# Per-batch adapter product, up-projection, one-expert LoRA and residual add

A Trainium2 kernel in raw Bass, and a series of changes to it. Each change is traced through the code, then its result is given.

For each batch the kernel multiplies `x` by the weight matrix chosen from `ids`, multiplies the result by `w_up`, adds one expert's low-rank term picked by a gate, and adds `x` back. The float32 operands of the two large products are split into a high part by the scalar engine and a low remainder by the vector engine, and the tensor engine computes three partial products of them in PSUM. Batches below `PLAIN` use the ordinary block product, and later batches use seven Strassen-Winograd products whose weight sums T1 to T4 are built once. Raw, staged and split tensors share bytes (`wide_raw` with `wide_lo`, `wide_stage` with `wide_hi`), so a split overwrites its source. Five engine programs run side by side and are ordered against one another only by counting semaphores such as `y_ready`, `t_ready`, `row_step` and `product_done`.

## The inputs

The reference program's inputs, by name, type and shape:

~~~text
x: float32 [8, 256, 1024]
itok_B_3_7: int32 [8]
L0_cond_weight: float32 [8, 1024, 1024]
L0_ffn_W_up: float32 [1024, 1024]
L0_ffn_gate_w: float32 [4, 1024]
L0_ffn_expert_bias: float32 [4]
L0_ffn_lora_A: float32 [4, 8, 1024]
L0_ffn_lora_B: float32 [4, 1024, 8]
~~~

## The kernel

This version passes the check below.

~~~python
from contextlib import ExitStack
import concourse.bass as bass
from concourse import mybir
P = 128
F32 = mybir.dt.float32
F32R = mybir.dt.float32r
ALU = mybir.AluOpType
AX_X = mybir.AxisListType.X
A11, S1, A12, A22, S2, S3, S4 = range(7)
A21 = S1
B11, B21, B22, T1, T2, T3, T4 = range(7)
B12 = T4
def build(nc, xT, x, ids, w, w_up, gl, lora_b, bias, out):
    B, S, H = x.shape
    KC = H // P
    OC = H // P
    T = S // P
    A = w.shape[0] // OC
    E = bias.shape[1]
    ER = lora_b.shape[0]
    R = ER // E
    GL = ER + E
    Q = OC // 2
    HALF = H // 2
    RAWS = 7
    RING = 4
    AHEAD = 3
    HALVES = 2
    HK = KC // HALVES
    QUARTERS = 4
    QK = KC // QUARTERS
    XQ = 4
    XK = KC // XQ
    XD = 2
    XS = KC // XD
    UNITS = 8
    PLAIN = 1
    QUART = HALF // 2
    GATED = (B11, B21, T2, T3)
    GATES = ((B11, 0), (B21, 1), (T2, 1), (T3, 2))
    THIN = (B22, T1, T4)
    PARTS = 7
    SUMS = 5
    STEPS = 9
    WARM = 18
    BLOCKS = B * OC
    assert T == 2 and 4 * ER == P and HALF == 512 and B >= 4 and 2 * GL <= P
    def splits_at(b, c):
        n = b * OC + c + AHEAD
        if c < OC - AHEAD or (b > PLAIN and c < OC - 1):
            return (n,) if n < BLOCKS else ()
        return ()
    def splits_after(b):
        done = [n for c in range(OC) for n in splits_at(b, c)]
        return range(done[-1] + 1, min((b + 1) * OC + AHEAD, BLOCKS))
    UNIT_AT = {(0, 5): 0, (0, 6): 1, (0, 7): 2}
    UNITS_AFTER = range(3, UNITS)
    parts_before = [4 * min(b, PLAIN) + PARTS * max(b - PLAIN, 0) for b in range(B + 1)]
    rows_before = [4 * min(b, PLAIN) + 11 * max(b - PLAIN, 0) for b in range(B + 1)]
    sums_before = [SUMS * max(b - PLAIN, 0) for b in range(B + 1)]
    gates_before = [2 * min(b, PLAIN) + 4 * max(b - PLAIN, 0) for b in range(B + 1)]
    products_before = [PARTS * max(b - PLAIN, 0) for b in range(B + 1)]
    with ExitStack() as ctx:
        spot = (nc.sbuf_base + 31) // 32 * 32
        def place(shape):
            nonlocal spot
            at, n = spot, 4
            for d in shape[1:]:
                n *= d
            spot += (n + 31) // 32 * 32
            assert spot <= nc.sbuf_top, (spot, nc.sbuf_top)
            return at
        def sb(name, shape, dt=F32):
            return nc.alloc_sbuf_tensor_at(name, shape, dt, offset=place(shape))
        def sb_over(first, second, shape):
            at = place(shape)
            return (nc.alloc_sbuf_tensor_at(first, shape, F32, offset=at),
                    nc.alloc_sbuf_tensor_at(second, shape, F32R, offset=at))
        w_raw, w_lo = sb_over("w_raw", "w_lo", [P, RAWS, KC * P])
        w_hi = sb("w_hi", [P, RING, KC * P], F32R)
        x_at = place([P, 2, KC, S])
        x_raw = nc.alloc_sbuf_tensor_at("x_raw", [P, 2, KC, S], F32, offset=x_at)
        x_hilo = nc.alloc_sbuf_tensor_at("x_hilo", [P, 2, KC, S], F32R, offset=x_at)
        wide_stage, wide_hi = sb_over("wide_stage", "wide_hi", [P, len(GATED), Q, HALF + GL])
        thin_stage, thin_hi = sb_over("thin_stage", "thin_hi", [P, len(THIN), Q, HALF])
        wide_raw, wide_lo = sb_over("wide_raw", "wide_lo", [P, len(GATED), Q, HALF + GL])
        thin_raw, thin_lo = sb_over("thin_raw", "thin_lo", [P, len(THIN), Q, HALF])
        y_at = place([P, PARTS, Q, 2, P])
        y_raw = nc.alloc_sbuf_tensor_at("y_raw", [P, PARTS, Q, 2, P], F32, offset=y_at)
        y_parts = nc.alloc_sbuf_tensor_at("y_parts", [P, PARTS, Q, 2, P], F32R, offset=y_at)
        y_slot = Q * 2 * P * 4
        gl_raw = nc.alloc_sbuf_tensor_at("gl_raw", [P, 3 * Q, GL], F32, offset=y_at + S2 * y_slot)
        lb_raw = nc.alloc_sbuf_tensor_at("lb_raw", [P, H], F32, offset=y_at + S3 * y_slot)
        warm_f = nc.alloc_sbuf_tensor_at("warm_f", [P, 2 * S], F32, offset=y_at + S4 * y_slot)
        warm = nc.alloc_sbuf_tensor_at("warm", [P, 2 * S], F32R, offset=y_at + S4 * y_slot)
        small = sb("small", [P, 2, S])
        rows = sb("rows", [P, T, H])
        lb_parts = sb("lb_parts", [P, H], F32R)
        bias_sb = sb("bias_sb", [P, E])
        rank = sb("rank", [P, E])
        eye_f, eye = sb_over("eye_f", "eye", [P, P])
        g_kept = sb("g_kept", [P, 2, GL])
        zg = sb("zg", [P, T, GL])
        lg = sb("lg", [P, T, E])
        lmax = sb("lmax", [P, T])
        top = sb("top", [P, T, E])
        score = sb("score", [P, T, E])
        smax = sb("smax", [P, T])
        pick = sb("pick", [P, T, E])
        zm = sb("zm", [P, T, ER])
        z_parts = sb("z_parts", [P, T, P], F32R)
        zT = sb("zT", [P, T, P], F32R)
        def bank(name):
            return ctx.enter_context(nc.psum_tensor(name, [P, 512], F32))
        ps_y = [bank(f"ps_y{i}") for i in range(2)]
        def banks(name):
            return ctx.enter_context(nc.psum_tensor(name, [P, 2, 512], F32))
        ps_u, ps_v, ps_p = (banks(f"ps_{n}") for n in ("u", "v", "p"))
        ps_plain = {(0, 0): ps_u, (0, 1): ps_p[:, 0, :], (1, 0): ps_v, (1, 1): ps_p[:, 1, :]}
        def out_cols(ps):
            return ps[:, :, 0:QUART]
        def gate_out(ps):
            return ps[:, 1, QUART:QUART + GL]
        def sem(name):
            return ctx.enter_context(nc.semaphore(name))
        x_raw_in = [sem(f"x_raw_in{d}") for d in range(XD)]
        w_raw_in = [sem(f"w_raw_in{s}") for s in range(RAWS)]
        up_raw_in = [sem(f"up_raw_in{u}") for u in range(UNITS)]
        stage_in = {q: sem(f"stage_in{q}") for q in (T1, T2, T3, T4)}
        rows_in = [sem(f"rows_in{t}") for t in range(T)]
        gl_in = sem("gl_in")
        lb_in = sem("lb_in")
        bias_in = sem("bias_in")
        warm_step = sem("warm_step")
        warm_ready = sem("warm_ready")
        x_hi_ready = sem("x_hi_ready")
        x_ready = sem("x_ready")
        w_hi_ready = sem("w_hi_ready")
        w_ready = sem("w_ready")
        block_done = sem("block_done")
        up_hi_ready = sem("up_hi_ready")
        up_ready = sem("up_ready")
        t_sum = sem("t_sum")
        t_hi_ready = sem("t_hi_ready")
        t_ready = sem("t_ready")
        gl_sum = sem("gl_sum")
        gl_hi_ready = sem("gl_hi_ready")
        gl_ready = sem("gl_ready")
        lb_hi_ready = sem("lb_hi_ready")
        lb_ready = sem("lb_ready")
        eye_step = sem("eye_step")
        eye_ready = sem("eye_ready")
        rank_ready = sem("rank_ready")
        y_small_ready = sem("y_small_ready")
        y_full_ready = sem("y_full_ready")
        y_sum = sem("y_sum")
        y_hi_ready = sem("y_hi_ready")
        y_ready = sem("y_ready")
        product_done = sem("product_done")
        g_step = sem("g_step")
        z_done = sem("z_done")
        z_step = sem("z_step")
        z_parts_ready = sem("z_parts_ready")
        zt_done = sem("zt_done")
        zt_ready = sem("zt_ready")
        out_done = sem("out_done")
        row_step = sem("row_step")
        stored = [sem(f"stored{t}") for t in range(T)]
        block = ctx.enter_context(nc.Block())
        def up_hi(q, ks, cols=slice(0, HALF)):
            return wide_hi[:, GATED.index(q), ks, cols] if q in GATED else thin_hi[:, THIN.index(q), ks, cols]
        def up_stage(q, ks):
            return (wide_stage[:, GATED.index(q), ks, 0:HALF] if q in GATED else thin_stage[:, THIN.index(q), ks, :])
        def up_lo(q, ks, cols=slice(0, HALF)):
            return wide_lo[:, GATED.index(q), ks, cols] if q in GATED else thin_lo[:, THIN.index(q), ks, cols]
        def up_raw(q, ks):
            return wide_raw[:, GATED.index(q), ks, 0:HALF] if q in GATED else thin_raw[:, THIN.index(q), ks, :]
        def gate_hi(q):
            return wide_hi[:, GATED.index(q), :, HALF:HALF + GL]
        def gate_lo(q):
            return wide_lo[:, GATED.index(q), :, HALF:HALF + GL]
        def quarter_of(u):
            r, j, h = u // 4, u // 2 % 2, u % 2
            return ((B11, B12), (B21, B22))[r][h], slice(2 * j, 2 * j + 2), (r, h, j)
        def pair(j):
            return slice(2 * j, 2 * j + 2)
        T_ORDER = (T3, T2, T1, T4)
        def t_count(q, j):
            return 2 * T_ORDER.index(q) + j + 1
        SUM_ORDER = ((T3, 0), (T3, 1), (T2, 0), (T2, 1), (T1, 0), (T1, 1), (T4, 0), (T4, 1))
        def t_sum_count(q, j):
            return SUM_ORDER.index((q, j)) + 1
        @block.sync
        def _(sp):
            def adapter(b):
                i = sp.value_load(ids[0:1, b:b + 1])
                i = i + (i < 0) * A
                i = i * (i > -1)
                i = i + (i > A - 1) * (A - 1 - i)
                return sp.snap(i, min_val=0, max_val=A - 1)
            def load_w(n, i):
                if n >= RAWS:
                    sp.wait_ge(block_done, n - RAWS + 1)
                sp.dma_start(w_raw[:, n % RAWS, :], w[bass.ds(i * OC + n % OC, 1), :, :].rearrange("a p n -> (a p) n")
                             ).then_inc(w_raw_in[n % RAWS], 16)
            def load_x(b):
                sp.wait_ge(block_done, b * OC)
                for d in range(XD):
                    ks = slice(d * XS, (d + 1) * XS)
                    sp.dma_start(x_raw[:, 1, ks, :], xT[b, :, ks, :]).then_inc(x_raw_in[d], 16)
            def load_unit(u):
                q, ks, (r, h, j) = quarter_of(u)
                sp.dma_start(up_raw(q, ks), w_up[r, h, j, :, :].rearrange("p (i n) -> p i n", i=2)
                             ).then_inc(up_raw_in[u], 16)
            def load_stage(q, r, h):
                for j in range(2):
                    sp.dma_start(up_stage(q, pair(j)), w_up[r, h, j, :, :].rearrange("p (i n) -> p i n", i=2)
                                 ).then_inc(stage_in[q], 16)
            def load_rows(b):
                for t in range(T):
                    if b > 0:
                        sp.wait_ge(stored[t], b * 16)
                    sp.dma_start(rows[:, t, :], x[b, t * P:(t + 1) * P, :]).then_inc(rows_in[t], 16)
            def store_rows(b, t, n):
                sp.wait_ge(row_step, rows_before[b] + n)
                sp.dma_start(out[b, t * P:(t + 1) * P, :], rows[:, t, :]).then_inc(stored[t], 16)
            def store_part(b, t, j, n):
                sp.wait_ge(row_step, rows_before[b] + n)
                part = slice(j * HALF, (j + 1) * HALF)
                sp.dma_start(out[b, t * P:(t + 1) * P, part], rows[:, t, part]).then_inc(stored[t], 16)
            def store_quarter(b, t, j, n):
                sp.wait_ge(row_step, rows_before[b] + n)
                part = slice(j * QUART, (j + 1) * QUART)
                sp.dma_start(out[b, t * P:(t + 1) * P, part], rows[:, t, part]).then_inc(stored[t], 16)
            def store_batch(b):
                if b < PLAIN:
                    store_rows(b, 0, 2)
                    store_rows(b, 1, 4)
                else:
                    store_rows(b, 1, 10)
                    store_rows(b, 0, 11)
            def load_blocks(first, stop, i):
                for n in range(first, min(stop, BLOCKS)):
                    if n % OC == 0:
                        i = adapter(n // OC)
                    load_w(n, i)
                return i
            i = adapter(0)
            i = load_blocks(0, 4, i)
            for n in range(4, OC):
                load_unit(n - 4)
                i = load_blocks(n, n + 1, i)
            sp.dma_start(gl_raw[:, 0:2 * Q, :], gl[:, :, :]).then_inc(gl_in, 16)
            for u in range(4, UNITS):
                load_unit(u)
            for k in range(4):
                sp.dma_start(lb_raw[k * ER:(k + 1) * ER, :], lora_b[:, :]).then_inc(lb_in, 16)
            sp.dma_start(bias_sb[:, :], bias[:, :]).then_inc(bias_in, 16)
            i = load_blocks(OC, OC + 2, i)
            load_stage(T3, 0, 1)
            load_stage(T1, 1, 1)
            i = load_blocks(OC + 2, OC + 3, i)
            load_x(1)
            load_stage(T2, 0, 0)
            i = load_blocks(OC + 3, OC + 4, i)
            load_rows(0)
            i = load_blocks(OC + 4, OC + RAWS, i)
            for b in range(1, B):
                if b == PLAIN:
                    sp.wait_ge(out_done, PLAIN * 4)
                    load_stage(T4, 1, 0)
                store_batch(b - 1)
                first = b * OC + RAWS
                i = load_blocks(first, first + 3, i)
                load_rows(b)
                i = load_blocks(first + 3, first + OC - 1, i)
                if b + 1 < B:
                    load_x(b + 1)
                i = load_blocks(first + OC - 1, first + OC, i)
            store_rows(B - 1, 1, 11)
            store_part(B - 1, 0, 0, 11)
            store_quarter(B - 1, 0, 2, 12)
            store_quarter(B - 1, 0, 3, 13)
            sp.wait_ge(stored[0], (B + 2) * 16)
            sp.wait_ge(stored[1], B * 16)
        @block.gpsimd
        def _(pool):
            pool.memset(eye_f[:, :], 0.0).then_inc(eye_step, 1)
            pool.wait_ge(eye_step, 1)
            pool.affine_select(out=eye_f[:, :], in_=eye_f[:, :], compare_op=ALU.not_equal, fill=1.0,
                               base=0, pattern=[[-1, P]], channel_multiplier=1).then_inc(eye_step, 1)
            for e in range(E):
                pool.memset(rank[:, e:e + 1], float(E - e)).then_inc(rank_ready, 1)
            pool.wait_ge(gl_in, 16)
            pool.tensor_tensor(gl_raw[:, 2 * Q:3 * Q, :], gl_raw[:, Q:2 * Q, :], gl_raw[:, 0:Q, :], ALU.subtract
                               ).then_inc(gl_sum, 1)
        @block.scalar
        def _(act):
            def x_hi(b, q):
                act.wait_ge(x_raw_in[q * XD // XQ], (b + 1) * 16)
                ks = slice(q * XK, (q + 1) * XK)
                act.copy(x_hilo[:, 0, ks, :], x_raw[:, 1, ks, :]).then_inc(x_hi_ready, 1)
            def first_w_hi(q):
                act.wait_ge(w_raw_in[0], 16)
                part = slice(q * QK * P, (q + 1) * QK * P)
                act.copy(w_hi[:, 0, part], w_raw[:, 0, part]).then_inc(w_hi_ready, 1)
            def w_hi_part(n):
                if n >= RING:
                    act.wait_ge(block_done, n - RING + 1)
                act.wait_ge(w_raw_in[n % RAWS], (n // RAWS + 1) * 16)
                for h in range(HALVES):
                    part = slice(h * HK * P, (h + 1) * HK * P)
                    act.copy(w_hi[:, n % RING, part], w_raw[:, n % RAWS, part]
                             ).then_inc(w_hi_ready, QUARTERS // HALVES)
            def unit_hi(u):
                q, ks, _ = quarter_of(u)
                act.wait_ge(up_raw_in[u], 16)
                act.copy(up_hi(q, ks), up_raw(q, ks)).then_inc(up_hi_ready, 1)
            def t_hi(q, j):
                act.wait_ge(t_sum, t_sum_count(q, j))
                act.copy(up_hi(q, pair(j)), up_raw(q, pair(j))).then_inc(t_hi_ready, 1)
            def y_small(b, c):
                act.wait_ge(block_done, b * OC + c + 1)
                act.copy(small[:, c % 2, :], ps_y[c % 2][:, S:2 * S]).then_inc(y_small_ready, 1)
            def y_hi_part(p):
                act.copy(y_parts[:, p, :, 0, :], y_raw[:, p, :, 1, :]).then_inc(y_hi_ready, 1)
            def z_back(b):
                for t in range(T):
                    act.wait_ge(zt_done, b * T + t + 1)
                    act.copy(zT[:, t, :], ps_y[t][:, 0:P]).then_inc(zt_ready, 1)
            def gate_high(n):
                q, m = GATES[n]
                act.copy(gate_hi(q), gl_raw[:, m * Q:(m + 1) * Q, :]).then_inc(gl_hi_ready, 1)
            def constants():
                act.wait_ge(gl_sum, 1)
                gate_high(2)
                gate_high(3)
                act.wait_ge(lb_in, 4 * 16)
                act.copy(lb_parts[:, :], lb_raw[:, :]).then_inc(lb_hi_ready, 1)
                act.wait_ge(eye_step, 2)
                act.copy(eye[:, :], eye_f[:, :]).then_inc(eye_ready, 1)
            def first_product(b):
                for c in range(OC):
                    y_small(b, c)
                    for n in splits_at(b, c):
                        w_hi_part(n)
                    if c == 4:
                        act.wait_ge(y_full_ready, b * OC + Q)
                        y_hi_part(A11)
                        if b < PLAIN:
                            y_hi_part(A21)
                    if c == 5 and b >= PLAIN:
                        act.wait_ge(y_sum, sums_before[b] + 1)
                        y_hi_part(S3)
                    if (b, c) in UNIT_AT:
                        unit_hi(UNIT_AT[b, c])
                    if (b, c) == (0, 5):
                        act.wait_ge(gl_in, 16)
                        gate_high(0)
                        gate_high(1)
                    if b == PLAIN and 1 <= c < 5:
                        t_hi((T3, T2)[(c - 1) // 2], (c - 1) % 2)
                    if b == PLAIN and c in (5, 6):
                        for j in range(2):
                            t_hi((T1, T4)[c - 5], j)
            def plain(b):
                if b == 0:
                    unit_hi(UNITS_AFTER[0])
                act.wait_ge(y_full_ready, (b + 1) * OC)
                y_hi_part(A12)
                y_hi_part(A22)
                for u in UNITS_AFTER[1:]:
                    unit_hi(u)
                constants()
                for q in range(XQ):
                    x_hi(b + 1, q)
                w_hi_part(splits_after(b)[0])
                z_back(b)
                for n in splits_after(b)[1:]:
                    w_hi_part(n)
            def strassen(b):
                act.wait_ge(y_sum, sums_before[b] + 3)
                y_hi_part(S2)
                act.wait_ge(y_full_ready, (b + 1) * OC)
                y_hi_part(A12)
                act.wait_ge(y_sum, sums_before[b] + 5)
                y_hi_part(S1)
                y_hi_part(A22)
                y_hi_part(S4)
                if b + 1 < B:
                    for q in range(XQ):
                        x_hi(b + 1, q)
                z_back(b)
                for n in splits_after(b):
                    w_hi_part(n)
            for d in range(XD):
                ks = slice(d * XS, (d + 1) * XS)
                act.dma_start(x_raw[:, 1, ks, :], xT[0, :, ks, :]).then_inc(x_raw_in[d], 16)
            for q in range(XQ - 1):
                x_hi(0, q)
            for q in range(QUARTERS // 2):
                first_w_hi(q)
            x_hi(0, XQ - 1)
            for q in range(QUARTERS // 2, QUARTERS):
                first_w_hi(q)
            for n in range(1, AHEAD):
                w_hi_part(n)
            for b in range(B):
                first_product(b)
                if b < PLAIN:
                    plain(b)
                else:
                    strassen(b)
        @block.vector
        def _(dve):
            def x_lo(b, q):
                dve.wait_ge(x_hi_ready, b * XQ + q + 1)
                ks = slice(q * XK, (q + 1) * XK)
                dve.tensor_tensor(x_hilo[:, 1, ks, :], x_raw[:, 1, ks, :], x_hilo[:, 0, ks, :].bitcast(F32),
                                  ALU.subtract).then_inc(x_ready, 1)
            def first_w_lo(q):
                dve.wait_ge(w_hi_ready, q + 1)
                part = slice(q * QK * P, (q + 1) * QK * P)
                dve.tensor_tensor(w_lo[:, 0, part], w_raw[:, 0, part], w_hi[:, 0, part].bitcast(F32),
                                  ALU.subtract).then_inc(w_ready, 1)
            def w_lo_part(n):
                for h in range(HALVES):
                    dve.wait_ge(w_hi_ready, n * QUARTERS + (h + 1) * (QUARTERS // HALVES))
                    part = slice(h * HK * P, (h + 1) * HK * P)
                    dve.tensor_tensor(w_lo[:, n % RAWS, part], w_raw[:, n % RAWS, part],
                                      w_hi[:, n % RING, part].bitcast(F32), ALU.subtract
                                      ).then_inc(w_ready, QUARTERS // HALVES)
            def unit_lo(u):
                q, ks, _ = quarter_of(u)
                dve.wait_ge(up_hi_ready, u + 1)
                dve.tensor_tensor(up_lo(q, ks), up_raw(q, ks), up_hi(q, ks).bitcast(F32),
                                  ALU.subtract).then_inc(up_ready, 1)
            def t_raw(q, j):
                ks = pair(j)
                if q == T3:
                    dve.wait_ge(stage_in[T1], 32)
                    dve.wait_ge(stage_in[T3], 32)
                    ins = dve.tensor_tensor(up_raw(T3, ks), up_stage(T1, ks), up_stage(T3, ks),
                                            ALU.subtract)
                elif q == T2:
                    dve.wait_ge(stage_in[T2], 32)
                    dve.wait_ge(t_sum, t_sum_count(T3, j))
                    ins = dve.tensor_tensor(up_raw(T2, ks), up_raw(T3, ks), up_stage(T2, ks),
                                            ALU.add)
                elif q == T1:
                    dve.wait_ge(t_sum, t_sum_count(T2, j))
                    ins = dve.tensor_tensor(up_raw(T1, ks), up_stage(T1, ks), up_raw(T2, ks),
                                            ALU.subtract)
                else:
                    dve.wait_ge(stage_in[T4], 32)
                    dve.wait_ge(t_sum, t_sum_count(T2, j))
                    ins = dve.tensor_tensor(up_raw(T4, ks), up_stage(T4, ks), up_raw(T2, ks),
                                            ALU.subtract)
                ins.then_inc(t_sum, 1)
            def t_lo(q, j):
                dve.wait_ge(t_hi_ready, t_count(q, j))
                dve.tensor_tensor(up_lo(q, pair(j)), up_raw(q, pair(j)),
                                  up_hi(q, pair(j)).bitcast(F32), ALU.subtract).then_inc(t_ready, 1)
            def gate_low(n):
                q, m = GATES[n]
                dve.wait_ge(gl_hi_ready, n + 1)
                dve.tensor_tensor(gate_lo(q), gl_raw[:, m * Q:(m + 1) * Q, :], gate_hi(q).bitcast(F32),
                                  ALU.subtract).then_inc(gl_ready, 1)
            def lora_b_lo():
                dve.wait_ge(lb_hi_ready, 1)
                dve.tensor_tensor(lb_parts[2 * ER:P, :], lb_raw[2 * ER:P, :], lb_parts[2 * ER:P, :].bitcast(F32),
                                  ALU.subtract).then_inc(lb_ready, 1)
            def y_full(b, c):
                p = A11 if c < Q else A12
                dve.wait_ge(y_small_ready, b * OC + c + 1)
                dve.tensor_tensor(y_raw[:, p:p + 2, c % Q, 1, :],
                                  ps_y[c % 2][:, 0:S].rearrange("p (t n) -> p t n", t=T),
                                  small[:, c % 2, :].rearrange("p (t n) -> p t n", t=T), ALU.add
                                  ).then_inc(y_full_ready, 1)
            def y_add(to, a, c, op, ks=slice(0, Q)):
                dve.tensor_tensor(y_raw[:, to, ks, 1, :], y_raw[:, a, ks, 1, :], y_raw[:, c, ks, 1, :], op
                                  ).then_inc(y_sum, 1)
            def y_lo_part(b, n, p):
                dve.wait_ge(y_hi_ready, parts_before[b] + n)
                dve.tensor_tensor(y_parts[:, p, :, 1, :], y_raw[:, p, :, 1, :], y_parts[:, p, :, 0, :].bitcast(F32),
                                  ALU.subtract).then_inc(y_ready, 1)
            def add_row(b, t, j, ps, after=0):
                part = slice(j * HALF, (j + 1) * HALF)
                if after:
                    dve.wait_ge(row_step, rows_before[b] + after)
                row = rows[:, t, part].rearrange("p (h n) -> p h n", h=2)
                dve.tensor_tensor(row, ps, row, ALU.add).then_inc(row_step, 1)
            def choose(b):
                def link(i, ins):
                    ins.then_inc(z_step, 1)
                    dve.wait_ge(z_step, b * (STEPS - 1) + i)
                if b == 0:
                    dve.wait_ge(bias_in, 16)
                    dve.wait_ge(rank_ready, E)
                wide = [P, T, E]
                link(1, dve.tensor_tensor(lg[:, :, :], zg[:, :, ER:GL], bias_sb[:, :].unsqueeze(1).to_broadcast(wide),
                                          ALU.add))
                link(2, dve.reduce_max(lmax[:, :], lg[:, :, :], AX_X))
                link(3, dve.tensor_tensor(top[:, :, :], lg[:, :, :], lmax[:, :].unsqueeze(2).to_broadcast(wide),
                                          ALU.is_ge))
                link(4, dve.tensor_tensor(score[:, :, :], top[:, :, :], rank[:, :].unsqueeze(1).to_broadcast(wide),
                                          ALU.mult))
                link(5, dve.reduce_max(smax[:, :], score[:, :, :], AX_X))
                link(6, dve.tensor_tensor(pick[:, :, :], score[:, :, :], smax[:, :].unsqueeze(2).to_broadcast(wide),
                                          ALU.is_equal))
                for t in range(T):
                    ins = dve.tensor_tensor(zm[:, t, :].rearrange("p (e r) -> p e r", r=R),
                                            zg[:, t, 0:ER].rearrange("p (e r) -> p e r", r=R),
                                            pick[:, t, :].unsqueeze(2).to_broadcast([P, E, R]), ALU.mult)
                link(7, ins)
                quads = z_parts[:, :, :].rearrange("p t (k j n) -> p t k j n", k=2, j=2)
                for t in range(T):
                    twice = zm[:, t, :].unsqueeze(1).to_broadcast([P, 2, ER])
                    ins = dve.tensor_copy(quads[:, t, :, 0, :], twice)
                link(8, ins)
                for t in range(T):
                    twice = zm[:, t, :].unsqueeze(1).to_broadcast([P, 2, ER])
                    dve.tensor_tensor(quads[:, t, :, 1, :], twice, quads[:, t, :, 0, :].bitcast(F32), ALU.subtract
                                      ).then_inc(z_parts_ready, 1)
            def first_product(b):
                for c in range(OC):
                    if c == OC - 1 and b >= PLAIN:
                        dve.wait_ge(y_full_ready, b * OC + c)
                        y_add(S2, A22, S3, ALU.subtract, slice(0, Q - 1))
                    y_full(b, c)
                    if c == 3 and b >= PLAIN:
                        dve.wait_ge(y_full_ready, b * OC + Q)
                        y_add(S3, A11, A21, ALU.subtract)
                        dve.wait_ge(y_sum, sums_before[b] + 1)
                    for n in splits_at(b, c):
                        w_lo_part(n)
                    if c == 4:
                        y_lo_part(b, 1, A11)
                        if b < PLAIN:
                            y_lo_part(b, 2, A21)
                    if (b, c) == (0, 6):
                        gate_low(0)
                        gate_low(1)
                    if (b, c) in UNIT_AT:
                        unit_lo(UNIT_AT[b, c])
                    if b == PLAIN and c < 4:
                        t_raw((T1, T4)[c // 2], c % 2)
                    if b == PLAIN and c in (5, 6):
                        dve.wait_ge(t_sum, t_sum_count(T4, 1))
                        for j in range(2):
                            t_lo((T3, T2)[c - 5], j)
            def plain(b):
                if b == 0:
                    unit_lo(UNITS_AFTER[0])
                y_lo_part(b, 3, A12)
                y_lo_part(b, 4, A22)
                for u in UNITS_AFTER[1:]:
                    unit_lo(u)
                gate_low(2)
                gate_low(3)
                lora_b_lo()
                for j in range(2):
                    t_raw(T3, j)
                for q in range(XQ):
                    x_lo(b + 1, q)
                dve.wait_ge(z_done, b + 1)
                dve.tensor_copy(zg[:, 0, :], gate_out(ps_u)).then_inc(g_step, 1)
                dve.tensor_copy(zg[:, 1, :], gate_out(ps_v)).then_inc(g_step, 1)
                dve.wait_ge(g_step, gates_before[b] + 2)
                choose(b)
                for j in range(2):
                    t_raw(T2, j)
                for n in splits_after(b):
                    w_lo_part(n)
                for i, (t, j) in enumerate(((0, 0), (0, 1), (1, 0), (1, 1))):
                    dve.wait_ge(rows_in[t], (b + 1) * 16)
                    dve.wait_ge(out_done, b * 4 + i + 1)
                    add_row(b, t, j, out_cols(ps_plain[t, j]) if j == 0 else
                            ps_plain[t, j].rearrange("p (h n) -> p h n", h=2))
            def strassen(b):
                first, last = b == PLAIN, b == B - 1
                lora_before = PLAIN * 4 + (b - PLAIN) * 4
                def row_11_of_7():
                    dve.wait_ge(product_done, products_before[b] + 5)
                    add_row(b, 1, 1, ps_u[:, 0, :].rearrange("p (h n) -> p h n", h=2), after=5)
                def row_11_of_lora():
                    dve.wait_ge(out_done, lora_before + 1)
                    add_row(b, 1, 1, ps_y[1][:, :].rearrange("p (h n) -> p h n", h=2), after=7)
                dve.wait_ge(y_full_ready, (b + 1) * OC)
                y_add(S2, A22, S3, ALU.subtract, slice(Q - 1, Q))
                dve.wait_ge(y_sum, sums_before[b] + 3)
                y_lo_part(b, 2, S3)
                y_add(S4, A12, S2, ALU.subtract)
                y_add(S1, A21, A22, ALU.add)
                dve.wait_ge(y_sum, sums_before[b] + 5)
                y_lo_part(b, 3, S2)
                dve.wait_ge(rows_in[0], (b + 1) * 16)
                dve.wait_ge(product_done, products_before[b] + 1)
                dve.tensor_copy(g_kept[:, 0, :], gate_out(ps_u)).then_inc(g_step, 1)
                add_row(b, 0, 0, out_cols(ps_u))
                y_lo_part(b, 4, A12)
                y_lo_part(b, 5, S1)
                if not first:
                    y_lo_part(b, 6, A22)
                    y_lo_part(b, 7, S4)
                dve.wait_ge(rows_in[1], (b + 1) * 16)
                dve.wait_ge(product_done, products_before[b] + 2)
                dve.tensor_copy(g_kept[:, 1, :], gate_out(ps_v)).then_inc(g_step, 1)
                add_row(b, 1, 1, out_cols(ps_v))
                add_row(b, 1, 0, out_cols(ps_v))
                if first:
                    for j in range(2):
                        t_lo(T1, j)
                dve.wait_ge(product_done, products_before[b] + 3)
                dve.wait_ge(g_step, gates_before[b] + 2)
                dve.tensor_tensor(zg[:, 1, :], gate_out(ps_u), g_kept[:, 1, :], ALU.add).then_inc(g_step, 1)
                add_row(b, 1, 0, out_cols(ps_u), after=3)
                add_row(b, 1, 1, out_cols(ps_u), after=2)
                add_row(b, 0, 1, out_cols(ps_u))
                if first:
                    y_lo_part(b, 6, A22)
                    t_lo(T4, 0)
                    t_lo(T4, 1)
                    y_lo_part(b, 7, S4)
                elif not last:
                    x_lo(b + 1, 0)
                dve.wait_ge(product_done, products_before[b] + 4)
                dve.tensor_tensor(zg[:, 0, :], gate_out(ps_p), g_kept[:, 0, :], ALU.add).then_inc(g_step, 1)
                if first:
                    row_11_of_7()
                dve.wait_ge(g_step, gates_before[b] + 4)
                choose(b)
                if first:
                    x_lo(b + 1, 0)
                if not last:
                    x_lo(b + 1, 1)
                if not first:
                    row_11_of_7()
                if last:
                    add_row(b, 0, 1, ps_u[:, 0, :].rearrange("p (h n) -> p h n", h=2), after=6)
                else:
                    x_lo(b + 1, 2)
                    x_lo(b + 1, 3)
                splits = splits_after(b)
                for n in splits[0:2]:
                    w_lo_part(n)
                if first:
                    row_11_of_lora()
                for n in splits[2:]:
                    w_lo_part(n)
                if not first:
                    row_11_of_lora()
                dve.wait_ge(out_done, lora_before + 2)
                add_row(b, 0, 0, out_cols(ps_p), after=1)
                dve.wait_ge(out_done, lora_before + 3)
                add_row(b, 1, 0, ps_v[:, 0, :].rearrange("p (h n) -> p h n", h=2), after=4)
                dve.wait_ge(out_done, lora_before + 4)
                if not last:
                    dve.wait_ge(product_done, products_before[b] + 7)
                    add_row(b, 0, 1, ps_u[:, 0, :].rearrange("p (h n) -> p h n", h=2), after=6)
                else:
                    dve.wait_ge(row_step, rows_before[b] + 8)
                    for h in range(2):
                        dve.wait_ge(product_done, products_before[b] + 7 + h)
                        part = slice(HALF + h * QUART, HALF + (h + 1) * QUART)
                        dve.tensor_tensor(rows[:, 0, part], ps_u[:, h, 0:QUART], rows[:, 0, part], ALU.add
                                          ).then_inc(row_step, 1)
            dve.memset(warm_f[:, :], 0.0).then_inc(warm_step, 1)
            dve.wait_ge(warm_step, 1)
            dve.tensor_copy(warm[:, :], warm_f[:, :]).then_inc(warm_ready, 1)
            for q in range(XQ - 1):
                x_lo(0, q)
            for q in range(QUARTERS // 2):
                first_w_lo(q)
            x_lo(0, XQ - 1)
            for q in range(QUARTERS // 2, QUARTERS):
                first_w_lo(q)
            for n in range(1, AHEAD):
                w_lo_part(n)
            for b in range(B):
                first_product(b)
                if b < PLAIN:
                    plain(b)
                else:
                    strassen(b)
        @block.tensor
        def _(pe):
            def warm_up():
                pe.wait_ge(warm_ready, 1)
                for _ in range(WARM):
                    pe.matmul(ps_y[0][:, :], warm[:, 0:P], warm[:, :], start=True, stop=True)
            def first_product(b):
                for c in range(OC):
                    n = b * OC + c
                    if n >= 2:
                        pe.wait_ge(y_full_ready, n - 1)
                    if c == 1 and b > PLAIN:
                        pe.wait_ge(row_step, rows_before[b] - 3)
                    for k in range(KC):
                        if n == 0 and k % QK == 0:
                            pe.wait_ge(w_ready, k // QK + 1)
                        elif k % HK == 0:
                            pe.wait_ge(w_ready, n * QUARTERS + (k // HK + 1) * (QUARTERS // HALVES))
                        if c == 0 and k % XK == 0:
                            pe.wait_ge(x_ready, b * XQ + k // XK + 1)
                        if k % 2 == 0:
                            for i in (k, k + 1):
                                pe.matmul(ps_y[c % 2][:, :], w_hi[:, n % RING, i * P:(i + 1) * P], x_hilo[:, :, i, :],
                                          start=(i == 0), stop=False)
                            for i in (k, k + 1):
                                last = pe.matmul(ps_y[c % 2][:, S:2 * S], w_lo[:, n % RAWS, i * P:(i + 1) * P],
                                                 x_hilo[:, 0, i, :], start=False, stop=(i == KC - 1))
                    last.then_inc(block_done, 1)
            def quarter_wide(ps, p, q, k, start, stop, gated):
                for n, (y, up) in enumerate(((0, up_hi), (0, up_lo), (1, up_hi))):
                    for h in range(2):
                        end = (h + 1) * QUART + (GL if h == 1 and gated else 0)
                        last = pe.matmul(ps[:, h, 0:end - h * QUART], y_parts[:, p, k, y, :],
                                         up(q, k, slice(h * QUART, end)), start=start and n == 0,
                                         stop=stop and n == 2, skip_group_check=True)
                return last
            def quarter(ps, p, q, k, start, stop):
                pe.matmul(ps, y_parts[:, p, k, 0, :], up_hi(q, k), start=start, stop=False,
                          skip_group_check=True)
                pe.matmul(ps, y_parts[:, p, k, 0, :], up_lo(q, k), start=False, stop=False,
                          skip_group_check=True)
                return pe.matmul(ps, y_parts[:, p, k, 1, :], up_hi(q, k), start=False, stop=stop,
                                 skip_group_check=True)
            def transpose_z(b):
                for t in range(T):
                    pe.wait_ge(z_parts_ready, b * T + t + 1)
                    pe.matmul(ps_y[t][:, 0:P], z_parts[:, t, :], eye[:, :], start=True, stop=True
                              ).then_inc(zt_done, 1)
            def add_lora(b, t, j, ps, start=False):
                pe.wait_ge(zt_ready, b * T + t + 1)
                pe.matmul(ps, zT[:, t, :], lb_parts[:, j * HALF:(j + 1) * HALF],
                          start=start, stop=True, skip_group_check=True).then_inc(out_done, 1)
            def add_lora_wide(b, t, j, ps, start=False):
                pe.wait_ge(zt_ready, b * T + t + 1)
                for h in range(2):
                    first = j * HALF + h * QUART
                    last = pe.matmul(ps[:, h, 0:QUART], zT[:, t, :], lb_parts[:, first:first + QUART],
                                     start=start, stop=True, skip_group_check=True)
                last.then_inc(out_done, 1)
            def plain(b):
                def term(t, j, c):
                    left = ((A11, A12), (A21, A22))[t][c // Q]
                    right = ((B11, B12), (B21, B22))[c // Q][j]
                    if j == 0:
                        return quarter_wide(ps_plain[t, j], left, right, c % Q, c == 0, False, True)
                    return quarter(ps_plain[t, j], left, right, c % Q, c == 0, False)
                if b == 0:
                    pe.wait_ge(gl_ready, 2)
                for c in range(OC):
                    if b == 0 and c % 2 == 0:
                        pe.wait_ge(up_ready, c + 2)
                    if c == 0:
                        pe.wait_ge(y_ready, parts_before[b] + 2)
                    if c == Q:
                        pe.wait_ge(y_ready, parts_before[b] + 4)
                    term(0, 1, c)
                    term(0, 0, c)
                    last = term(1, 0, c)
                last.then_inc(z_done, 1)
                if b == 0:
                    pe.wait_ge(eye_ready, 1)
                    pe.wait_ge(lb_ready, 1)
                for c in range(OC):
                    if c == Q + 2:
                        transpose_z(b)
                    term(1, 1, c)
                add_lora_wide(b, 0, 0, ps_plain[0, 0])
                add_lora(b, 0, 1, ps_plain[0, 1])
                add_lora_wide(b, 1, 0, ps_plain[1, 0])
                add_lora(b, 1, 1, ps_plain[1, 1])
            def wait_for_sum(b, q, k):
                if b == PLAIN and q in T_ORDER and k % 2 == 0:
                    pe.wait_ge(t_ready, t_count(q, k // 2))
            def product(b, n, ps, p, q, start):
                for k in range(Q):
                    wait_for_sum(b, q, k)
                    last = quarter_wide(ps, p, q, k, start and k == 0, False, True)
                last.then_inc(product_done, 1)
            def product_thin(b, n, ps, p, q, start):
                for k in range(Q):
                    wait_for_sum(b, q, k)
                    last = quarter(ps, p, q, k, start and k == 0, False)
                    if n == (7 if b == PLAIN else 6) and k == 1:
                        transpose_z(b)
                last.then_inc(product_done, 1)
            def product_last(ps, p, q):
                for h in range(2):
                    cols = slice(h * QUART, (h + 1) * QUART)
                    for k in range(Q):
                        for n, (y, up) in enumerate(((0, up_hi), (0, up_lo), (1, up_hi))):
                            last = pe.matmul(ps[:, h, 0:QUART], y_parts[:, p, k, y, :], up(q, k, cols), start=False,
                                             stop=k == Q - 1 and n == 2, skip_group_check=True)
                    last.then_inc(product_done, 1)
            def strassen(b):
                y_before = parts_before[b]
                rows_done = rows_before[b]
                first = b == PLAIN
                if first:
                    pe.wait_ge(row_step, rows_done)
                    pe.wait_ge(gl_ready, len(GATES))
                pe.wait_ge(y_ready, y_before + 1)
                product(b, 1, ps_u, A11, B11, True)
                pe.wait_ge(y_ready, y_before + 2)
                product(b, 2, ps_v, S3, T3, True)
                pe.wait_ge(y_ready, y_before + 3)
                pe.wait_ge(row_step, rows_done + 1)
                product(b, 3, ps_u, S2, T2, False)
                pe.wait_ge(y_ready, y_before + 4)
                product(b, 4, ps_p, A12, B21, True)
                pe.wait_ge(y_ready, y_before + 5)
                pe.wait_ge(row_step, rows_done + 6)
                product_thin(b, 5, ps_u[:, 0, :], S1, T1, True)
                pe.wait_ge(row_step, rows_done + 3)
                pe.wait_ge(y_ready, y_before + 6)
                product_thin(b, 6, ps_v[:, 0, :], A22, T4, True)
                if first:
                    pe.wait_ge(row_step, rows_done + 7)
                    pe.wait_ge(y_ready, y_before + 7)
                    product_thin(b, 7, ps_u[:, 0, :], S4, B22, False)
                pe.wait_ge(zt_ready, b * T + 2)
                add_lora(b, 1, 1, ps_y[1][:, :], True)
                add_lora_wide(b, 0, 0, ps_p)
                add_lora(b, 1, 0, ps_v[:, 0, :])
                if first:
                    add_lora(b, 0, 1, ps_u[:, 0, :])
                elif b < B - 1:
                    pe.wait_ge(row_step, rows_done + 7)
                    add_lora(b, 0, 1, ps_u[:, 0, :])
                    pe.wait_ge(y_ready, y_before + 7)
                    product_thin(b, 7, ps_u[:, 0, :], S4, B22, False)
                else:
                    pe.wait_ge(row_step, rows_done + 8)
                    add_lora_wide(b, 0, 1, ps_u, True)
                    pe.wait_ge(y_ready, y_before + 7)
                    product_last(ps_u, S4, B22)
            warm_up()
            for b in range(B):
                first_product(b)
                if b < PLAIN:
                    plain(b)
                else:
                    strassen(b)
def kernel(x, itok_B_3_7, L0_cond_weight, L0_ffn_W_up, L0_ffn_gate_w, L0_ffn_expert_bias, L0_ffn_lora_A,
           L0_ffn_lora_B):
    import numpy as np
    import concourse.bacc as bacc
    from concourse.bass_utils import run_bass_kernel_spmd
    x, ids, w, w_up, gate_w, bias, lora_a, lora_b = (np.asarray(a) for a in (
        x, itok_B_3_7, L0_cond_weight, L0_ffn_W_up, L0_ffn_gate_w, L0_ffn_expert_bias, L0_ffn_lora_A,
        L0_ffn_lora_B))
    B, S, H = x.shape
    A = w.shape[0]
    E, R, _ = lora_a.shape
    C = H // P
    arrays = {
        "xT": x.reshape(B, S, C, P).transpose(0, 3, 2, 1),
        "x": x,
        "ids": ids.reshape(1, B),
        "w": w.reshape(A, C, P, C, P).transpose(0, 1, 4, 3, 2).reshape(A * C, P, H),
        "w_up": w_up.T.reshape(2, 2, 2, P, 2, H // 2).transpose(0, 4, 1, 3, 2, 5).reshape(2, 2, 2, P, H),
        "gl": np.concatenate([lora_a.reshape(E * R, H), gate_w]).T.reshape(C, P, E * R + E).transpose(1, 0, 2),
        "lora_b": lora_b.transpose(0, 2, 1).reshape(E * R, H),
        "bias": np.broadcast_to(bias, (P, E)),
    }
    arrays = {k: np.ascontiguousarray(a) for k, a in arrays.items()}
    nc = bacc.Bacc("TRN2", target_bir_lowering=False, num_devices=1, dynamic_dma_scratch_size=1024)
    args = {k: nc.dram_tensor(f"{k}_dram", a.shape, mybir.dt.from_np(a.dtype), kind="ExternalInput").ap()
            for k, a in arrays.items()}
    out = nc.dram_tensor("out_dram", x.shape, F32, kind="ExternalOutput").ap()
    build(nc, *args.values(), out)
    r = run_bass_kernel_spmd(nc, [{f"{k}_dram": a for k, a in arrays.items()}], core_ids=[0])
    return r.results[0]["out_dram"]
~~~

## The check

Each version is built for the chip and then run in the instruction-level simulator with its race detector on. The run must end, and the outputs must be finite and agree with the reference within bounds. A version can fail by a data race (a PSUM bank conflict among them), a semaphore race, a deadlock, NaN or inf, wrong values, a read of memory that it has not written, or a refusal by the build. The simulator fills memory that was never written with NaN and refuses most reads of bytes that still belong to an earlier tile.

## Change 1, to the kernel above

~~~diff
--- before.py
+++ after.py
@@ -112,7 +112,7 @@
         zT = sb("zT", [P, T, P], F32R)
         def bank(name):
             return ctx.enter_context(nc.psum_tensor(name, [P, 512], F32))
-        ps_y = [bank(f"ps_y{i}") for i in range(2)]
+        print(spot, nc.sbuf_top); ps_y = [bank(f"ps_y{i}") for i in range(2)]
         def banks(name):
             return ctx.enter_context(nc.psum_tensor(name, [P, 2, 512], F32))
         ps_u, ps_v, ps_p = (banks(f"ps_{n}") for n in ("u", "v", "p"))
@@ -619,8 +619,8 @@
                 add_row(b, 0, 1, out_cols(ps_u))
                 if first:
                     y_lo_part(b, 6, A22)
-                    t_lo(T4, 0)
-                    t_lo(T4, 1)
+                    for j in range(2):
+                        t_lo(T4, j)
                     y_lo_part(b, 7, S4)
                 elif not last:
                     x_lo(b + 1, 0)
@@ -773,17 +773,12 @@
                 add_lora(b, 0, 1, ps_plain[0, 1])
                 add_lora_wide(b, 1, 0, ps_plain[1, 0])
                 add_lora(b, 1, 1, ps_plain[1, 1])
-            def wait_for_sum(b, q, k):
-                if b == PLAIN and q in T_ORDER and k % 2 == 0:
-                    pe.wait_ge(t_ready, t_count(q, k // 2))
             def product(b, n, ps, p, q, start):
                 for k in range(Q):
-                    wait_for_sum(b, q, k)
                     last = quarter_wide(ps, p, q, k, start and k == 0, False, True)
                 last.then_inc(product_done, 1)
             def product_thin(b, n, ps, p, q, start):
                 for k in range(Q):
-                    wait_for_sum(b, q, k)
                     last = quarter(ps, p, q, k, start and k == 0, False)
                     if n == (7 if b == PLAIN else 6) and k == 1:
                         transpose_z(b)
@@ -806,15 +801,23 @@
                 pe.wait_ge(y_ready, y_before + 1)
                 product(b, 1, ps_u, A11, B11, True)
                 pe.wait_ge(y_ready, y_before + 2)
+                if first:
+                    pe.wait_ge(t_ready, t_count(T3, 1))
                 product(b, 2, ps_v, S3, T3, True)
                 pe.wait_ge(y_ready, y_before + 3)
                 pe.wait_ge(row_step, rows_done + 1)
+                if first:
+                    pe.wait_ge(t_ready, t_count(T2, 1))
                 product(b, 3, ps_u, S2, T2, False)
                 pe.wait_ge(y_ready, y_before + 4)
                 product(b, 4, ps_p, A12, B21, True)
                 pe.wait_ge(y_ready, y_before + 5)
                 pe.wait_ge(row_step, rows_done + 6)
+                if first:
+                    pe.wait_ge(t_ready, t_count(T1, 1))
                 product_thin(b, 5, ps_u[:, 0, :], S1, T1, True)
+                if first:
+                    pe.wait_ge(t_ready, t_count(T4, 1))
                 pe.wait_ge(row_step, rows_done + 3)
                 pe.wait_ge(y_ready, y_before + 6)
                 product_thin(b, 6, ps_v[:, 0, :], A22, T4, True)
~~~

The change prints `spot` and `nc.sbuf_top`, writes the `t_lo(T4, j)` calls as a loop, and replaces the per-`k` `wait_for_sum` with one `t_ready` wait ahead of each product using a T quarter. Two things are to be checked: whether `t_ready` can reach each `t_count(q, 1)` without a product held behind that wait, and whether each wait covers both halves of its quarter.

`t_ready` gains one per `t_lo` call. In `first_product(PLAIN)` the vector engine calls it for T3 at `c` 5 and for T2 at `c` 6, so it reaches 4 without any Strassen product. `t_lo(T1, j)` follows `dve.wait_ge(product_done, products_before[b] + 2)`, and `t_lo(T4, j)` follows the wait for `+ 3`. The tensor engine waits for 2 before product 2, 4 before product 3, 6 before product 5 and 8 before product 6. Reaching 6 and 8 takes only products 1 to 3, which stand ahead of those two waits, so no wait holds its own supplier.

`T_ORDER` is T3, T2, T1, T4, and each pair of calls runs `j` 0 then 1, so `t_count(q, 1)` is the place of the second half: 2, 4, 6, 8. The Trainium skill's page "PSUM — Partial Sum Buffer" calls the VectorE queue strict FIFO, so the first half is counted too. Each `t_lo` has itself waited for the same count of `t_hi_ready`, which covers `up_hi`. The loop issues the same two T4 calls.

Verdict: it passes the check.

Result: the version passed the check.

## Change 2, to the kernel above

~~~diff
--- before.py
+++ after.py
@@ -783,7 +783,6 @@
                 last.then_inc(product_done, 1)
             def product_thin(b, n, ps, p, q, start):
                 for k in range(Q):
-                    wait_for_sum(b, q, k)
                     last = quarter(ps, p, q, k, start and k == 0, False)
                     if n == (7 if b == PLAIN else 6) and k == 1:
                         transpose_z(b)
~~~

The change removes the `wait_for_sum` call from `product_thin`, so the products on T1 and T4 no longer wait on `t_ready` themselves. Two things are to be checked: whether the remaining `y_ready` and `row_step` waits order `t_lo(T1, j)` before the product that reads T1, and whether they order `t_lo(T4, j)` before the product that reads T4.

Product 5 reads T1 after `pe.wait_ge(row_step, rows_done + 6)`. In the first Strassen batch the vector engine issues three `add_row` calls, then `t_lo(T1, 0)` and `t_lo(T1, 1)`, then the `zg` add and three more `add_row` calls. The sixth `row_step` increment thus lies four instructions behind `t_lo(T1, 1)` in a strict FIFO queue, so T1 is ordered.

After that sixth add the vector engine issues `y_lo_part(b, 6, A22)`, `t_lo(T4, 0)`, `t_lo(T4, 1)` and `y_lo_part(b, 7, S4)`. Product 6 waits for `row_step` at `rows_done + 3` and `y_ready` at `y_before + 6`. The sixth `y_ready` increment belongs to the A22 part, one instruction ahead of `t_lo(T4, 0)`. At `k` 0 the first matmul reads `up_hi(T4, 0)`, which the scalar engine wrote before the A22 high part, so that read is ordered. The second matmul reads `up_lo(T4, 0)` in `thin_lo`, and both of its waits can be met while `t_lo(T4, 0)` has yet to write there. Those bytes then still hold the unsplit T4 sum of `thin_raw`, a race.

Verdict: it fails with a data race.

Result: the version failed with a data race.

~~~text
RaceCondition: Single-core race (core 0)
READ(thin_lo_61) without proper synchronization with prior op WRITE(thin_lo_61) which is DVE instruction #130, but this READ is only synchronized with DVE instructions through #129.
Prior Instruction I-1816 : DVE TensorTensor wait:S[t_hi_ready]>=7 out=[dt.float32r@thin_lo_61_set+4096:[[6144, 128], [1, 1024]]] in=[dt.float32@thin_raw_60_set+4096:[[6144, 128], [1, 1024]], dt.float32@thin_hi_57_set+4096:[[6144, 128], [1, 1024]]] op=AluOpType.subtract  update:S[t_ready]++1
Current Instruction I-3310 :  PE Matmult out=[dt.float32@ps_v_set:[[1024, 128], [1, 512]]] in=[dt.float32r@thin_lo_61_set+4096:[[6144, 128], [1, 512]], dt.float32r@y_parts_63_set+3072:[[7168, 128], [1, 128]]] start_tensor_calc=False stop_tensor_calc=False tile_size=(128, 128) tile_position=(0, 0) 
~~~

## Change 3, on top of change 1

~~~diff
--- before.py
+++ after.py
@@ -34,7 +34,7 @@
     XD = 2
     XS = KC // XD
     UNITS = 8
-    PLAIN = 1
+    PLAIN = 2
     QUART = HALF // 2
     GATED = (B11, B21, T2, T3)
     GATES = ((B11, 0), (B21, 1), (T2, 1), (T3, 2))
@@ -47,7 +47,7 @@
     assert T == 2 and 4 * ER == P and HALF == 512 and B >= 4 and 2 * GL <= P
     def splits_at(b, c):
         n = b * OC + c + AHEAD
-        if c < OC - AHEAD or (b > PLAIN and c < OC - 1):
+        if c < OC - AHEAD or (b == 1 and c == 5) or (b > PLAIN and c < OC - 1):
             return (n,) if n < BLOCKS else ()
         return ()
     def splits_after(b):
@@ -112,7 +112,7 @@
         zT = sb("zT", [P, T, P], F32R)
         def bank(name):
             return ctx.enter_context(nc.psum_tensor(name, [P, 512], F32))
-        print(spot, nc.sbuf_top); ps_y = [bank(f"ps_y{i}") for i in range(2)]
+        ps_y = [bank(f"ps_y{i}") for i in range(2)]
         def banks(name):
             return ctx.enter_context(nc.psum_tensor(name, [P, 2, 512], F32))
         ps_u, ps_v, ps_p = (banks(f"ps_{n}") for n in ("u", "v", "p"))
~~~

The change sets `PLAIN` to 2, so two batches take the plain path, adds a case for batch 1 to `splits_at`, and removes a print. Two things are to be checked: whether `up_raw` holds unsplit weights whenever `plain` calls `unit_hi` and `unit_lo`, and whether each `t_sum` count awaited in batch `PLAIN` implies the sum named by `t_sum_count` is complete.

`up_raw` and `up_lo` share bytes: `sb_over("wide_raw", "wide_lo", ...)`. `plain` guards unit 3 with `if b == 0`, but `for u in UNITS_AFTER[1:]` runs units 4 to 7 on every call. With `PLAIN = 2` there are two calls. In batch 0 `unit_lo(4)` writes the low part of B21, blocks 0 and 1, over its raw weights in `wide_raw`. In batch 1 `act.wait_ge(up_raw_in[u], 16)` is already met, and `unit_hi(4)` copies from `up_raw(B21, ...)`, bytes that now belong to `wide_lo`. The vector engine's repeated `unit_lo(4)` stands behind `y_lo_part(b, 4, A22)` and so behind the scalar copy just ahead of `unit_hi(4)`; its wait on `up_hi_ready` is already met, and it reads the same `up_raw` bytes, so whichever of the two runs first makes the bad read. On a chip B21's high part would be overwritten with a value made from its remainder.

`t_sum` is a second fault. Each plain pass runs `t_raw` for T3 and T2, four increments, so it reads 8 before batch 2. `t_sum_count(T1, 0)` is 5 and `t_sum_count(T4, 1)` is 8, so those counts no longer stand for their sums. Those waits lie in batch 2; the read of overwritten bytes comes in batch 1.

Verdict: it reads memory that it has not written, or goes out of bounds.

Result: the version read memory that it had not written, or went out of bounds.

~~~text
RuntimeError: Attempt to read data for sbuf tensor wide_raw_58 (id: 15) accessed memory that's potentially conflicting with
  - wide_lo_59 (line 78, 
~~~

## Change 4, to the kernel above

~~~diff
--- before.py
+++ after.py
@@ -814,7 +814,11 @@
                 product(b, 4, ps_p, A12, B21, True)
                 pe.wait_ge(y_ready, y_before + 5)
                 pe.wait_ge(row_step, rows_done + 6)
+                if first:
+                    pe.wait_ge(t_ready, t_count(T1, 1))
                 product_thin(b, 5, ps_u[:, 0, :], S1, T1, True)
+                if first:
+                    pe.wait_ge(t_ready, t_count(T4, 1))
                 pe.wait_ge(row_step, rows_done + 3)
                 pe.wait_ge(y_ready, y_before + 6)
                 product_thin(b, 6, ps_v[:, 0, :], A22, T4, True)
~~~

The change adds, in the first Strassen batch, a `t_ready` wait for all of T1 before product 5 and for all of T4 before product 6, keeping `wait_for_sum`. Two things are to be checked: whether the vector engine can finish `t_lo(T1, 1)` without product 5, and whether it can finish `t_lo(T4, 1)` without product 6 or anything after it.

`t_count(T1, 1)` is 6, and the sixth `t_ready` increment is `t_lo(T1, 1)` in `strassen`. Ahead of it the vector engine waits for `product_done` at `+ 1` and `+ 2`, for the row loads, for `y_hi_ready` up to the fifth part, and for `t_hi_ready` at 6, which the scalar engine supplies at `c` 5 of `first_product`. Of the seven products it needs only 1 and 2. The new wait also follows `pe.wait_ge(row_step, rows_done + 6)`, whose sixth add is issued behind `t_lo(T1, 1)`, so the count is already there.

`t_count(T4, 1)` is 8. `t_lo(T4, 1)` stands after `dve.wait_ge(product_done, products_before[b] + 3)` and `y_lo_part(b, 6, A22)`, and `t_hi_ready` gets its 7 and 8 at `c` 6. The vector engine's wait for `products_before[b] + 4` comes behind it. The tensor engine has issued products 1 to 5 before this wait, so nothing from product 6 onward is needed. The kept `wait_for_sum` calls, for 5 to 8 here, then find their counts met, and every read stays ordered.

Verdict: it passes the check.

Result: the version passed the check.
